# A change to a kernel

A Trainium2 kernel in raw Bass. Each change is traced through the code before it is run; then its result is given, and at the end why.

## The inputs

From the reference program:

~~~python
kernel_name = 'mk_prb_d2_jaxref_r4_d173a2'
~~~

The reference program's inputs, by name, type and shape:

~~~text
L0_attn_x: float32 [8, 512, 256]
L0_attn_Wqkv: float32 [16, 256, 48]
L0_attn_bqkv: float32 [16, 48]
L0_attn_Wout: float32 [256, 256]
L0_attn_bout: float32 [256]
L0_ffn_gate_w: float32 [8, 256]
L0_ffn_gate_b: float32 [8]
L0_ffn_w1: float32 [8, 256, 352]
L0_ffn_b1: float32 [8, 352]
L0_ffn_w3: float32 [8, 256, 352]
L0_ffn_b3: float32 [8, 352]
L0_ffn_w2: float32 [8, 352, 256]
L0_ffn_b2: float32 [8, 256]
L0_ffn_sw1: float32 [256, 352]
L0_ffn_sb1: float32 [352]
L0_ffn_sw3: float32 [256, 352]
L0_ffn_sb3: float32 [352]
L0_ffn_sw2: float32 [352, 256]
L0_ffn_sb2: float32 [256]
L1_attn_Wz: float32 [4, 256, 64]
L1_attn_bz: float32 [4, 64]
L1_attn_Wh: float32 [4, 256, 64]
L1_attn_bh: float32 [4, 64]
L1_attn_Wg: float32 [256, 256]
L1_attn_bg: float32 [256]
L1_ffn_gate: float32 [8, 256]
L1_ffn_corr_bias: float32 [8]
L1_ffn_w1: float32 [8, 128, 128]
L1_ffn_w2: float32 [8, 128, 128]
L1_ffn_fc1_w: float32 [128, 256]
L1_ffn_fc2_w: float32 [256, 128]
L1_ffn_up_w: float32 [1024, 256]
L1_ffn_down_w: float32 [256, 1024]
~~~

## The kernel

This version passes the check below. Parts that the changes do not touch are left out, as marked.

~~~python
from contextlib import ExitStack
import concourse.bass as bass
from concourse import mybir
F32 = mybir.dt.float32
F16 = mybir.dt.float16
BF16 = mybir.dt.bfloat16
I32 = mybir.dt.int32
U32 = mybir.dt.uint32
ALU = mybir.AluOpType
ACT = mybir.ActivationFunctionType
AX = mybir.AxisListType
P = 128
NB, S, D = 8, 512, 256
T = NB * S
DC = D // P
TT = S // P
NH, HD = 16, 16
# ... lines 18 to 21 left out
ETOK = 256
# ... lines 23 to 33 left out
HEAD_TILES = SHARED_TILES - TAIL_TILES
# ... lines 35 to 48 left out
STK, AUG = 96, 97
GH = 4
# ... lines 51 to 53 left out
A_UNITS = (((0, 1, 2, 3), 0), ((0, 1), 1), ((2, 3), 1), ((0,), 2), ((1,), 2), ((2,), 2), ((3,), 2),
# ... lines 55 to 68 left out
class Carried:
    def __init__(self, nc, ctx):
        def sb(name, shape, dt=F32):
            return ctx.enter_context(nc.sbuf_tensor(name, shape, dt))
# ... lines 73 to 92 left out
        self.sem = ctx.enter_context(nc.semaphore(name))
        self.per = per_step
    def at(self, step, n=None):
        v = step * self.per + (self.per if n is None else n)
        return max(v, 0) if isinstance(v, int) else v
# ... lines 98 to 104 left out
def mix_phase(nc, x, w, dram, consts, route, carried):
    with ExitStack() as ctx:
        def sb(name, shape, dt=F32):
            return ctx.enter_context(nc.sbuf_tensor(name, shape, dt))
        def ps(name, shape, dt=F32):
            return ctx.enter_context(nc.psum_tensor(name, shape, dt))
        def sig(name, per):
            return Signal(nc, ctx, name, per)
        identf, identb, ones_b, tri, iota8 = (consts[k] for k in ("identf", "identb", "ones_b", "tri", "iota8"))
        mask_qk = consts["mask_qk"]
        wqkv32 = carried.wqkv32
        wout32 = carried.second[:, 0:2 * DC * D].bitcast(F32).rearrange("p (c n) -> p c n", c=DC)
        gate32 = sb("gate32", [P, DC, E])
        wqkv_hi, wqkv_lo = (sb(f"wqkv_{k}", [P, DC, 3 * D], F16) for k in ("hi", "lo"))
        wout_hi, wout_lo = (sb(f"wout_{k}", [P, DC, D], F16) for k in ("hi", "lo"))
        gate_hi, gate_lo = (sb(f"gate_{k}", [P, DC, E], F16) for k in ("hi", "lo"))
# ... lines 121 to 136 left out
        qk_hi, qk_lo = (sb(f"qk_{k}", [P, 4, S], F16) for k in ("hi", "lo"))
        q32 = carried.turned[:, 0:2, :, :, :].rearrange("p a b c n -> p (a b c n)").bitcast(F32).rearrange("p (m s) -> p m s", m=2)
        q_stack = sb("q_stack", [AUG, 2, NH, S], F16)
        k_stack = sb("k_stack", [AUG, 2, NH, S], F16)
        v_aug = sb("v_aug", [P, 2, TT, NH, VW])
        neg_max = sb("neg_max", [P, 2, 32], F16)
        max_rows = sb("max_rows", [P, 2, 32], F16)
        p32 = sb("p32", [P, 2, GH, PCOLS])
        o_cols = sb("o_cols", [P, 2, S])
        ones16 = o_cols[:, 1, 0:S // 2].bitcast(F16)
        row_sum = sb("row_sum", [P, 2, TT, GH])
# ... lines 148 to 164 left out
        bank = [ps(f"bank{i}", [P, 512]) for i in range(8)]
        w_loaded = sig("w_loaded", 16 * 8)
        w_hi = sig("w_hi", 3)
# ... lines 168 to 171 left out
        stacks_cleared = [sig(f"stacks_cleared{u}", 2) for u in range(2)]
# ... lines 173 to 184 left out
        qk_psum = sig("qk_psum", 4)
        q32_s = sig("q32_s", 2)
        qk_hi_s = sig("qk_hi_s", 4)
        q_lo_s = sig("q_lo_s", 2)
        k_lo_s = sig("k_lo_s", 2)
# ... lines 190 to 195 stand in the diff
        lg_shifted = sig("lg_shifted", 2)
        ex_s = sig("ex_s", 1)
        rt = sig("rt", 20)
        rank_psum = sig("rank_psum", 1)
        a_psum = sig("a_psum", AU)
# ... lines 201 to 221 left out
        w2_32 = qk_lo[:, :, :].rearrange("p a s -> p (a s)").bitcast(F32)[:, 0:len(HT) * D].rearrange("p (m n) -> p m n", m=len(HT))
        s_bank, a_bank, out_bank, turn = bank[0:3], bank[3:5], bank[5], bank[6:8]
        first_x, first_q, first_k, first_v = (bank[0], bank[1]), (bank[2], bank[3]), (bank[4], bank[1]), (bank[5], bank[6])
        last_t, last_out = (bank[0], bank[1]), (bank[2], bank[3])
# ... lines 226 to 229 left out
        def group(s):
            return s // GH + LEAD
        block = ctx.enter_context(nc.Block())
        @block.sync
        def _(sp):
            sp.dma_start(gate32[:, :, :], w["gate0"].rearrange("(c p) n -> p c n", p=P)).then_inc(w_loaded.sem, 16)
            sp.dma_start(wout32, w["wout"].rearrange("(c p) n -> p c n", p=P)).then_inc(w_loaded.sem, 16)
            sp.dma_start(bqk[:, :], w["bqk"]).then_inc(w_loaded.sem, 16)
            sp.dma_start(bv_row[:, :], w["bv"].partition_broadcast(P)).then_inc(w_loaded.sem, 16)
            sp.dma_start(bout_row[:, :], w["bout"].partition_broadcast(P)).then_inc(w_loaded.sem, 16)
            sp.dma_start(gateb_row[:, :], w["gate_b"].partition_broadcast(P)).then_inc(w_loaded.sem, 16)
            sp.dma_start(carried.bias[:, :], w["b13"][0]).then_inc(w_loaded.sem, 16)
            sp.dma_start(shared_b2_row[:, :], w["b2"][0, 0].partition_broadcast(P)).then_inc(w_loaded.sem, 16)
            def load_x(b):
                sp.wait_ge(xb_ready.sem, xb_ready.at(b - 1))
                sp.dma_start(xr[:, :, :], rows(x, b)).then_inc(x_loaded.sem, 16)
            def store_xn(b):
                sp.wait_ge(xn_ready.sem, xn_ready.at(b))
                sp.dma_start(rows(dram["xn"], b), xn[:, :, :]).then_inc(xn_stored.sem, 16)
            def store_xT(b):
                sp.wait_ge(xT_lo_s.sem, xT_lo_s.at(b))
                for k, of in enumerate((xT_hi, xT_lo)):
                    for h in range(2):
                        sp.dma_start(dram["xnT"][2 * b + h][:, k], of[:, :, h * ETOK:(h + 1) * ETOK]).then_inc(xT_stored.sem, 16)
            def load_shared():
# ... lines 255 to 260 left out
                sp.wait_ge(qk_stored.sem, qk_stored.at(2 * NB - 1))
# ... lines 262 to 264 left out
                for n in range(2):
                    sp.dma_start(carried.turned[:, n], turned_tile(dram["xnT"], n)).then_inc(turned_loaded[n].sem, 16)
            def store_x1(b):
                sp.wait_ge(x1_ready.sem, x1_ready.at(b))
                sp.dma_start(rows(dram["x1"], b), x1[:, :, :]).then_inc(x1_stored.sem, 16)
            def store_hi(b, half):
                hi_rows = dram["qk_hi"].rearrange("(a m p) s -> p m a s", a=2, p=P)[:, half]
                hi_tile = qk_hi[:, :, :].rearrange("p (a m) s -> p m a s", a=2)[:, half]
                sp.wait_ge(qk_hi_s.sem, qk_hi_s.at(b, 2 * half + 2))
                sp.dma_start(hi_rows, hi_tile).then_inc(qk_stored.sem, 16)
            def load_stacks(b, half):
                u, heads = b % 2, slice(half * NH // 2, (half + 1) * NH // 2)
                lo_rows = dram["qk_lo"].rearrange("(a m p) s -> p m a s", a=2, p=P)[:, half]
                lo_tile = qk_lo[:, :, :].rearrange("p (a m) s -> p m a s", a=2)[:, half]
# ... lines 279 to 291 stand in the diff
            def fetch_heads(u, heads, fetched):
                hi, lo = (dram[k].rearrange("(a h d) s -> a d h s", a=2, d=HD)[:, :, heads, :] for k in ("qk_hi", "qk_lo"))
                for r, (q, k) in enumerate(((hi, hi), (hi, lo), (lo, hi))):
                    sp.dma_start(q_stack[HD * r:HD * r + HD, u, heads, :], q[0]).then_inc(fetched.sem, 16)
                    sp.dma_start(k_stack[HD * r:HD * r + HD, u, heads, :], k[1]).then_inc(fetched.sem, 16)
            sp.wait_ge(filled.sem, filled.at(0))
            for u in range(2):
# ... lines 299 to 305 stand in the diff
                if half == 0:
                    store_xT(0)
            store_xn(1)
            for b in range(NB):
                if b + 2 < NB:
                    load_x(b + 2)
# ... lines 312 to 326 left out
                if b == 0:
                    tail = dram["y_routed"][(USED_TILES - SHARED_TILES) * ETOK:ROUTED_TILES * ETOK, :].rearrange("(p c) d -> p c d", p=P)
# ... lines 329 to 336 left out
        def _(pool):
# ... lines 338 to 341 left out
            def clear(stack, u):
                words = stack[0:STK, u, :, :].rearrange("p h s -> p (h s)").bitcast(F32)
                pool.memset(words, 0.0).then_inc(stacks_cleared[u].sem, 1)
# ... lines 345 to 349 left out
            def x_bias(b):
                pool.wait_ge(x1_ready.sem, x1_ready.at(b - 3))
                pool.wait_ge(xn_ready.sem, xn_ready.at(b))
                pool.tensor_tensor(xb[:, b % 3, :, :], xr[:, :, :], bout_row[:, :].unsqueeze(1).to_broadcast([P, TT, D]),
                                   ALU.add).then_inc(xb_ready.sem, 1)
            def q_low(b, m):
                pool.wait_ge(qk_hi_s.sem, qk_hi_s.at(b, 2 * m + 1))
                pool.tensor_tensor(qk_lo[:, m, :], q32[:, m, :], qk_hi[:, m, :], ALU.subtract).then_inc(q_lo_s.sem, 1)
            def causal(s, part):
                pool.wait_ge(p_exp.sem, p_exp.at(s, part + 2))
                p = p32[:, s // GH % 2, s % GH, :]
                diagonal = (p[:, 0:8 * P].rearrange("p (k c) -> p k c", k=2)[:, :, 0:P],
                            p[:, 7 * P:9 * P].rearrange("p (k c) -> p k c", k=2))[part]
                pool.affine_select(out=diagonal, in_=diagonal, pattern=[[0, 2], [1, P]], compare_op=ALU.is_ge,
                                   fill=0.0, base=0, channel_multiplier=-1).then_inc(p_masked.sem, 1)
# ... lines 365 to 383 stand in the diff
                for n in range(U):
                    at = U * h + n
                    if n == 0:
                        causal(s, 1)
                    if n == 2 and s + 1 < NB * NH:
                        causal(s + 1, 0)
                    if b + 1 < NB:
                        if at - 3 in AT_Q:
                            q_low(b + 1, AT_Q.index(at - 3))
                    if b + 2 < NB:
                        if at == AT_RSTD:
                            inverse_std(b + 2)
                        if at == AT_XB:
                            x_bias(b + 2)
        @block.scalar
# ... lines 399 to 407 stand in the diff
                act.wait_ge(xT_stored.sem, xT_stored.at(b - 1))
                act.activation(xT_hi[:, c, :], of[:, :], ACT.Copy).then_inc(xT_hi_s.sem, 1)
            def q_scaled(b, m, of):
                act.wait_ge(qk_psum.sem, qk_psum.at(b, 2 * m + 1))
                act.wait_ge(q_lo_s.sem, q_lo_s.at(b - 1, m + 1))
                act.activation(q32[:, m, :], of[:, :], ACT.Identity, bias=bq[:, m:m + 1],
                               scale=HD ** -0.5).then_inc(q32_s.sem, 1)
            def q_high(b, m):
                act.wait_ge(q32_s.sem, q32_s.at(b, m + 1))
                act.wait_ge(qk_stored.sem, qk_stored.at(2 * (b - 1) + m))
                act.activation(qk_hi[:, m, :], q32[:, m, :], ACT.Copy).then_inc(qk_hi_s.sem, 1)
            def k_high(b, m, of):
                act.wait_ge(qk_psum.sem, qk_psum.at(b, 2 * m + 2))
                act.activation(qk_hi[:, 2 + m, :], of[:, :], ACT.Identity, bias=bqk[:, 2 + m:3 + m]).then_inc(qk_hi_s.sem, 1)
# ... lines 422 to 424 left out
            def out_high(b, c, of):
                act.wait_ge(oT_psum.sem, oT_psum.at(b, c + 1))
                act.wait_ge(proj_psum.sem, proj_psum.at(b - 1))
                act.activation(oT_hi[:, c, :], of[:, :], ACT.Copy).then_inc(oT_hi_s.sem, 1)
            def exps(s, n):
                act.wait_ge(s_psum.sem, s_psum.at(s, n + 1))
                if n == 0 and s % GH == 0:
                    act.wait_ge(pv_done.sem, pv_done.at(s // GH - 2))
                cols = slice(*P_COLS[n])
                act.activation(p32[:, s // GH % 2, s % GH, cols], s_bank[n][:, 0:cols.stop - cols.start],
                               ACT.Exp).then_inc(p_exp.sem, 1)
            def load_max(g, quarters):
                b, h0 = g // NG, GH * (g % NG)
                act.wait_ge(max_rows_s.sem, max_rows_s.at(g))
                for q in quarters:
                    to = q_stack[STK:AUG, b % 2, h0:h0 + GH, :].rearrange("o h (t q c) -> o q h t c", t=TT, q=4)[:, q]
                    of = max_rows[32 * q:32 * q + GH * TT, g % 2, :]
                    act.dma_start(to.rearrange("o h t c -> o (h t) c"), of).then_inc(max_loaded[g % 2].sem, 16)
            def out_copy(g):
                act.wait_ge(pv_done.sem, pv_done.at(g))
                act.wait_ge(o_turned.sem, o_turned.at(g - 2))
                act.activation(o_cols[:, g % 2, :], out_bank[:, :], ACT.Copy).then_inc(o_copied.sem, 1)
            def split_shared(n):
                loads = shared_in_loaded if n < 2 else shared_out_loaded
                act.wait_ge(loads.sem, loads.at(0))
                if n < 2:
                    act.activation(carried.w13_hi[:, n, :], w13_32[n], ACT.Copy).then_inc(w_hi.sem, 1)
                elif n == 2:
                    act.activation(carried.w2_hi[:, 0:2, :], w2_32[:, 0:2, :], ACT.Copy).then_inc(w_hi.sem, 1)
                else:
# ... lines 455 to 465 stand in the diff
            for n in range(U):
                exps(0, n)
            for s in range(NB * NH):
                b, h = s // NH, s % NH
                for n in range(U):
                    at = U * h + n
                    if s + 1 < NB * NH:
                        exps(s + 1, n)
                    if at % (U * GH) in AT_MAX and LEAD < group(s) <= GROUPS:
                        load_max(group(s) - 1, AT_MAX[at % (U * GH)])
                    if s >= GH and at % (U * GH) == AT_COPY:
                        out_copy(s // GH - 1)
# ... lines 478 to 489 left out
                            router_exp(b + 1)
                    elif at - 28 in AT_SHARED:
                        split_shared(AT_SHARED.index(at - 28))
            out_copy(GROUPS - 1)
            for c in range(DC):
# ... lines 495 to 503 stand in the diff
            def norm_stats(b, tiles):
                dve.wait_ge(x_loaded.sem, x_loaded.at(b))
                for t in tiles:
                    st = dve.bn_stats(stats[:, t, :], xr[:, t, :])
                if tiles[-1] < TT - 1:
# ... lines 509 to 516 left out
            def normalise(b, tiles):
                dve.wait_ge(dve_ln.sem, dve_ln.at(b))
                dve.wait_ge(rstd_s.sem, rstd_s.at(b))
                dve.wait_ge(xT_psum.sem, xT_psum.at(b - 1))
                dve.wait_ge(xn_stored.sem, xn_stored.at(b - 1))
                for t in tiles:
                    st = dve.tensor_scalar(xn[:, t, :], xr[:, t, :], mv[:, t, 0:1], rstd[:, t:t + 1],
                                           ALU.subtract, ALU.mult)
                if tiles[-1] == TT - 1:
                    st.then_inc(xn_ready.sem, 1)
            def x_low(b, c, of):
                dve.wait_ge(xT_hi_s.sem, xT_hi_s.at(b, c + 1))
                dve.tensor_tensor(xT_lo[:, c, :], of[:, :], xT_hi[:, c, :], ALU.subtract).then_inc(xT_lo_s.sem, 1)
            def k_low(b, m, of):
                dve.wait_ge(qk_hi_s.sem, qk_hi_s.at(b, 2 * m + 2))
                dve.scalar_tensor_tensor(qk_lo[:, 2 + m, :], of[:, :], bqk[:, 2 + m:3 + m], qk_hi[:, 2 + m, :],
                                         ALU.add, ALU.subtract).then_inc(k_lo_s.sem, 1)
            def v_bias(b, g, of):
# ... lines 535 to 537 left out
                dve.tensor_tensor(v_aug[:, b % 2, 2 * g:2 * g + 2, :, 0:HD],
                                  of[:, :].rearrange("p (t h d) -> p t h d", t=2, d=HD),
                                  bv_row[:, :].rearrange("p (h d) -> p h d", d=HD).unsqueeze(1).to_broadcast([P, 2, NH, HD]),
# ... lines 541 to 598 left out
            def divide(i):
# ... lines 600 to 602 left out
                sums = out_bank[:, :].rearrange("p (t h d) -> p t h d", t=TT, h=GH)
                dve.reciprocal(row_sum[:, i % 2, :, :], sums[:, :, :, HD]).then_inc(o_sum.sem, 1)
                dve.wait_ge(o_sum.sem, o_sum.at(i))
                dve.tensor_tensor(o_rows[:, b % 2, :, g * GH * HD:(g + 1) * GH * HD].rearrange("p t (h d) -> p t h d", h=GH),
                                  sums[:, :, :, 0:HD],
                                  row_sum[:, i % 2, :, :].unsqueeze(3).to_broadcast([P, TT, GH, HD]),
                                  ALU.mult).then_inc(o_ready.sem, 1)
            def out_low(b, c, of):
                dve.wait_ge(oT_hi_s.sem, oT_hi_s.at(b, c + 1))
                dve.tensor_tensor(oT_lo[:, c, :], of[:, :], oT_hi[:, c, :], ALU.subtract).then_inc(oT_lo_s.sem, 1)
            def residual(b, g, of):
                dve.wait_ge(x1_stored.sem, x1_stored.at(b - 1))
                dve.wait_ge(proj_psum.sem, proj_psum.at(b, g + 1))
                dve.tensor_tensor(x1[:, 2 * g:2 * g + 2, :], of[:, :].rearrange("p (t n) -> p t n", t=2),
                                  xb[:, b % 3, 2 * g:2 * g + 2, :], ALU.add).then_inc(x1_ready.sem, 1)
            def maxima(g, i):
                heads, j = A_UNITS[i]
# ... lines 620 to 622 left out
                dve.tensor_reduce(neg_max[:, g % 2, 0:GH * TT].rearrange("p (h t) -> p h t", t=TT)[:, heads[0]:heads[-1] + 1, j],
                                  a_bank[c % 2][:, 0:len(heads) * w].rearrange("p (x w) -> p x w", w=w), AX.X,
# ... lines 625 to 629 left out
            def split_shared(n):
                dve.wait_ge(w_hi.sem, w_hi.at(1, n + 1))
# ... lines 632 to 635 left out
                else:
                    rows = slice(0, HT[2][1])
# ... lines 638 to 640 left out
            normalise(0, range(TT))
            dve.wait_ge(w_hi.sem, 1)
            dve.tensor_tensor(wqkv_lo[:, :, :], wqkv32, wqkv_hi[:, :, :], ALU.subtract).then_inc(w_lo.sem, 1)
            for c in range(DC):
                x_low(0, c, first_x[c])
            dve.wait_ge(w_loaded.sem, w_loaded.at(0))
            dve.tensor_scalar(bq[:, :], bqk[:, 0:2], HD ** -0.5, None, ALU.mult).then_inc(bq_scaled.sem, 1)
            dve.wait_ge(w_hi.sem, 2)
# ... lines 649 to 666 stand in the diff
                    at, i = U * h + n, U * (s % GH) + n
                    if group(s) < GROUPS:
                        if i < AU:
                            maxima(group(s), i)
                        else:
                            turn_maxima(group(s))
# ... lines 673 to 677 left out
                    if s >= 2 * GH and i == AT_DIVIDE:
                        divide(s // GH - 2)
# ... lines 680 to 684 left out
                    if b + 1 < NB:
                        if at - 2 in AT_X_T:
                            x_low(b + 1, AT_X_T.index(at - 2), turn_x[AT_X_T.index(at - 2)])
                        if at - 2 in AT_K:
                            k_low(b + 1, AT_K.index(at - 2), turn_k[AT_K.index(at - 2)])
# ... lines 690 to 695 left out
                    if b + 2 < NB:
                        if at in AT_STATS:
                            norm_stats(b + 2, halves[AT_STATS.index(at)])
                        if at in AT_NORM:
                            normalise(b + 2, range(AT_NORM.index(at), AT_NORM.index(at) + 1))
            divide(GROUPS - 2)
            divide(GROUPS - 1)
            for c in range(DC):
                out_low(NB - 1, c, last_t[c])
            for g in range(2):
# ... lines 706 to 711 stand in the diff
                if b >= 1 and c == 0:
                    pe.wait_ge(v_ready.sem, v_ready.at(b - 1))
                elif b >= 1:
                    pe.wait_ge(lg_shifted.sem, lg_shifted.at(b - 1))
                for t in range(TT):
                    mm = pe.transpose(to[:, t * P:(t + 1) * P], xn[:, t, c * P:(c + 1) * P], identf[:, :])
                mm.then_inc(xT_psum.sem, 1)
            def q_products(b, m, to):
# ... lines 720 to 725 left out
                cols = slice(m * P, (m + 1) * P)
                three_products(pe, to[:, :], lambda c: wqkv_hi[:, c, cols], lambda c: wqkv_lo[:, c, cols],
                               lambda c: xT_hi[:, c, :], lambda c: xT_lo[:, c, :], range(DC)).then_inc(qk_psum.sem, 1)
            def k_products(b, m, to):
# ... lines 730 to 733 left out
                cols = slice((2 + m) * P, (3 + m) * P)
                three_products(pe, to[:, :], lambda c: wqkv_hi[:, c, cols], lambda c: wqkv_lo[:, c, cols],
                               lambda c: xT_hi[:, c, :], lambda c: xT_lo[:, c, :], range(DC)).then_inc(qk_psum.sem, 1)
            def v_products(b, g, to):
                if b >= 1 and g == 0:
                    pe.wait_ge(q32_s.sem, q32_s.at(b))
                elif b >= 1:
                    pe.wait_ge(k_lo_s.sem, k_lo_s.at(b))
                for t in (2 * g, 2 * g + 1):
                    tok = slice(t * P, (t + 1) * P)
                    mm = three_products(pe, to[:, (t % 2) * D:(t % 2 + 1) * D],
# ... lines 745 to 747 left out
            def logits(b):
                pe.wait_ge(v_ready.sem, v_ready.at(b, 1))
                for t in range(TT):
                    tok = slice(t * P, (t + 1) * P)
                    mm = three_products(pe, turn_lg[:, t * E:(t + 1) * E], lambda c: xT_hi[:, c, tok], lambda c: xT_lo[:, c, tok],
                                        lambda c: gate_hi[:, c, :], lambda c: gate_lo[:, c, :], range(DC))
                mm.then_inc(lg_psum.sem, 1)
            def rank_sums(b):
                if b + 1 < NB:
                    pe.wait_ge(q32_s.sem, q32_s.at(b + 1, 1))
# ... lines 758 to 761 left out
            def scores_q(g, i):
                b, h0, c = g // NG, GH * (g % NG), AU * g + i
                u, to = b % 2, a_bank[c % 2]
                if i == 0 and g == 0:
                    pe.wait_ge(first_heads_loaded.sem, first_heads_loaded.at(0))
# ... lines 767 to 771 left out
                heads, j = A_UNITS[i]
                w = (j + 1) * P
                for at, h in enumerate(heads):
                    pe.matmul(to[:, at * w:(at + 1) * w], q_stack[0:STK, u, h0 + h, j * P:(j + 1) * P],
                              k_stack[0:STK, u, h0 + h, 0:w], start=at == 0, stop=False)
                diagonal = to[:, 0:len(heads) * w].rearrange("p (x w) -> p x w", w=w)[:, :, j * P:w]
                pe.matmul(diagonal, identb[:, :], mask_qk[:, 0:len(heads), :], start=False, stop=True).then_inc(a_psum.sem, 1)
            def scores_k(s, n):
                b, h = s // NH, s % NH
                u, to = b % 2, s_bank[n]
                if n == 0 and h % GH == 0:
                    g = s // GH
# ... lines 784 to 786 left out
                if n < 2:
                    mm = pe.matmul(to[:, 0:S - n * P], k_stack[0:AUG, u, h, n * P:(n + 1) * P], q_stack[0:AUG, u, h, n * P:S],
                                   start=True, stop=True)
                else:
                    pe.matmul(to[:, 0:P], k_stack[0:AUG, u, h, 3 * P:S], q_stack[0:AUG, u, h, 3 * P:S], start=True, stop=True)
                    mm = pe.matmul(to[:, P:3 * P], k_stack[0:AUG, u, h, 2 * P:3 * P], q_stack[0:AUG, u, h, 2 * P:S],
                                   start=True, stop=True)
                mm.then_inc(s_psum.sem, 1)
            def values(g, ks):
                b = g // NG
                if 0 in ks:
# ... lines 798 to 800 left out
                    pe.wait_ge(p_masked.sem, p_masked.at(GH * g + GH - 1))
                for k in ks:
                    for h in range(GH):
                        mm = pe.matmul(out_bank[VW * h:VW * (h + 1), k * P:S], v_aug[:, b % 2, k, GH * (g % NG) + h, :],
# ... lines 805 to 807 left out
            def turn_out(g):
                pe.wait_ge(o_copied.sem, o_copied.at(g))
                for j in range(TT):
                    cols = slice(j * P, (j + 1) * P)
                    mm = pe.transpose(out_bank[:, cols], o_cols[:, g % 2, cols], identf[:, :])
                mm.then_inc(o_turned.sem, 1)
            def out_transposes(b, c, to):
# ... lines 815 to 819 left out
                for t in range(TT):
                    mm = pe.transpose(to[:, t * P:(t + 1) * P], o_rows[:, b % 2, t, c * P:(c + 1) * P], identf[:, :])
                mm.then_inc(oT_psum.sem, 1)
            def out_products(b, g, to):
                if g == 0:
                    pe.wait_ge(oT_lo_s.sem, oT_lo_s.at(b))
                for t in (2 * g, 2 * g + 1):
                    tok = slice(t * P, (t + 1) * P)
                    mm = three_products(pe, to[:, (t % 2) * D:(t % 2 + 1) * D],
# ... lines 829 to 836 stand in the diff
                k_products(0, m, first_k[m])
            for g in range(2):
# ... lines 839 to 844 stand in the diff
                    scores_q(g, i)
            for n in range(U):
                scores_k(0, n)
            for s in range(NB * NH):
                b, h = s // NH, s % NH
                for n in range(U):
                    at, i = U * h + n, U * (s % GH) + n
                    if s + 1 < NB * NH:
# ... lines 853 to 855 left out
                    if s >= GH:
                        if i in AT_VALUES:
                            values(s // GH - 1, AT_VALUES[i])
                    if s >= 2 * GH and i == AT_TURN:
                        turn_out(s // GH - 2)
# ... lines 861 to 886 left out
def constants(nc, ctx, w, carried):
    def sb(name, shape, dt=F32):
        return ctx.enter_context(nc.sbuf_tensor(name, shape, dt))
    c = {"identf": sb("identf", [P, P]), "identb": sb("identb", [P, P], BF16), "ones_b": sb("ones_b", [P, P], BF16),
         "tri": sb("tri", [P, P], BF16), "iota8": sb("iota8", [P, E]),
         "mask_qk": sb("mask_qk", [P, TT, P], BF16),
         "eps_col": sb("eps_col", [P, TT])}
    with ExitStack() as own:
# ... lines 895 to 900 left out
        def _(sp):
# ... lines 902 to 904 left out
        def _(pool):
# ... lines 906 to 921 left out
class Front:
    def __init__(self, nc, ctx):
        def sb(name, shape, dt=F32):
            return ctx.enter_context(nc.sbuf_tensor(name, shape, dt))
        def sig(name, per):
            return Signal(nc, ctx, name, per)
        self.minus_half = sb("l1_minus_half", [P, TT])
        self.nothing = sb("nothing", [P, TT])
# ... lines 930 to 955 left out
def experts_phase(nc, w, dram, consts, route, packed, front, carried):
# ... lines 957 to 960 left out
    with ExitStack() as ctx:
        def sb(name, shape, dt=F32):
            return ctx.enter_context(nc.sbuf_tensor(name, shape, dt))
        def sig(name, per):
            return Signal(nc, ctx, name, per)
# ... lines 966 to 1002 left out
        bank = [ctx.enter_context(nc.psum_tensor(f"xbank{i}", [P, 512], F32)) for i in range(8)]
# ... lines 1004 to 1072 left out
        def _(sp):
# ... lines 1074 to 1079 left out
            def load_biases(e, u):
                sp.dma_start(b13[:, u, :], row(w["b13"], e)).then_inc(b_loaded.sem, 16)
                for half in range(HALF):
                    if is_int(e, 0):
                        of = dram["x1"][(HEAD_TILES - 1) * ETOK + half * P:(HEAD_TILES - 1) * ETOK + (half + 1) * P, :]
                    else:
                        of = row(w["b2"], e)[0].partition_broadcast(P)
                    sp.dma_start(b2[:, u, half, :], of).then_inc(b_loaded.sem, 16)
# ... lines 1088 to 1104 left out
            def load_turned(n, tile, read):
                sp.wait_ge(gu_psum.sem, gu_psum.at(read))
                sp.dma_start(turned[:, n % TURNED], turned_tile(dram["xnT"], tile)).then_inc(turned_loaded[n % TURNED].sem, 16)
            def store(i, to, at):
                sp.wait_ge(y_ready.sem, y_ready.at(i))
                sp.dma_start(to[bass.ds(at * ETOK, ETOK), :].rearrange("(t p) d -> p t d", p=P), y[:, :, :]).then_inc(y_stored.sem, 16)
# ... lines 1111 to 1141 left out
            def last(e, u, first):
                if is_int(e, 0):
# ... lines 1144 to 1148 left out
                    sp.dma_start(front.x2[:, 0, :, :], token_rows(dram["y"])).then_inc(front.x2_base.sem, 16)
            def prologue():
                sp.dma_start(turned[:, 2], turned_tile(dram["xnT"], 2)).then_inc(turned_loaded[2].sem, 16)
# ... lines 1152 to 1157 left out
        def _(pool):
# ... lines 1159 to 1221 left out
        def _(act):
            def split_in(e, u, c, first):
                act.wait_ge(e_loaded.sem, e_loaded.at(e - 1))
                act.wait_ge(gu_psum.sem, gu_psum.at(first, 0))
                act.activation(w13_hi[u][:, c, :], w13_32[:, u, c, :], ACT.Copy).then_inc(e_hi.sem, 1)
            def split_out(e, u, first):
                act.wait_ge(y_psum.sem, y_psum.at(first, 0))
                act.activation(w2_hi[u][:, 0:2, :], w2_32[:, u, 0:2, :], ACT.Copy).then_inc(e_hi.sem, 1)
                act.activation(w2_hi[u][0:HT[2][1], 2, :], w2_32[0:HT[2][1], u, 2, :], ACT.Copy).then_inc(e_hi.sem, 1)
            def x_part(i):
                act.wait_ge(gT_psum.sem, gT_psum.at(i - (HEAD_TILES - 1)))
                act.wait_ge(gu_psum.sem, gu_psum.at(i, 0))
                act.activation(xT_hi[:, :, :], bank[3][:, :].rearrange("p (c t) -> p c t", c=DC), ACT.Copy).then_inc(gT_hi_s.sem, 1)
            def new_expert(e, u):
                act.wait_ge(b_loaded.sem, b_loaded.at(e))
            def bias1(i, bias, m):
                M = HT[m][1]
                act.wait_ge(gu_psum.sem, gu_psum.at(i, m + 1))
                act.activation(a1[0:M, m, :], bank[m][0:M, 0:ETOK], ACT.Identity, bias=bias[0:M, m:m + 1]).then_inc(a1_s.sem, 1)
# ... lines 1241 to 1246 left out
            def pack_part(n):
                cols = bass.ds(n * PACK_PART, PACK_PART)
                act.wait_ge(pack_loaded.sem, pack_loaded.at(n))
                act.activation(pack_hi[:, cols], pack32[:, cols], ACT.Copy).then_inc(pack_hi_s.sem, 1)
# ... lines 1251 to 1273 left out
            def tail(i, u):
                for c in range(DC):
                    act.wait_ge(front.xT_psum.sem, front.xT_psum.at(0, c + 1))
                    act.activation(front.xT_hi[:, c, :], front_bank[c][:, :], ACT.Copy).then_inc(front.xT_hi_s.sem, 1)
            def prologue():
                act.activation(identh[:, :], identf[:, :], ACT.Copy).then_inc(identh_s.sem, 1)
# ... lines 1280 to 1287 left out
        def _(dve):
# ... lines 1289 to 1431 left out
            def table():
                n = ROUTED_SLOTS // P
                dve.wait_ge(table_psum.sem, 1)
                dve.tensor_scalar(tokens[:, :], bank[0][:, 0:n], float(T // 2), None, ALU.add).then_inc(tokens_s.sem, 1)
# ... lines 1436 to 1438 left out
        def _(pe):
# ... lines 1440 to 1524 left out
def layer1_phase(nc, w, dram, consts, route, packed, front, carried, out):
    w_hi, w_lo = packed
    with ExitStack() as ctx:
        def sb(name, shape, dt=F32):
            return ctx.enter_context(nc.sbuf_tensor(name, shape, dt))
        def sig(name, per):
            return Signal(nc, ctx, name, per)
# ... lines 1532 to 1539 left out
        minus_half, nothing, minus_mean, shift = front.minus_half, front.nothing, front.minus_mean, front.shift
# ... lines 1541 to 1573 left out
        bank = [ctx.enter_context(nc.psum_tensor(f"ybank{i}", [P, 512], F32)) for i in range(8)]
# ... lines 1575 to 1583 left out
        lg_psum = sig("l1_lg_psum", 1)
# ... lines 1585 to 1651 left out
        def _(sp):
# ... lines 1653 to 1655 left out
            def next_rows(b, u):
                sp.wait_ge(x2_sum.sem, x2_sum.at(b - 1, 1))
                sp.nop(nofuse=True)
                sp.dma_start(base[:, :, :], rows(dram["y"], b)).then_inc(x2_base.sem, 16)
# ... lines 1660 to 1662 left out
            def step(b, u, before, more):
# ... lines 1664 to 1666 left out
                sp.dma_start(dram["wT"], wT[:, :]).then_inc(wT_stored.sem, 16)
# ... lines 1668 to 1670 left out
                sp.dma_start(w_bc[:, :, :], dram["wT"].partition_broadcast(P)).then_inc(w_bc_loaded.sem, 16)
# ... lines 1672 to 1679 left out
        def _(pool):
# ... lines 1681 to 1712 left out
        def _(act):
            act.wait_ge(loaded.sem, loaded.at(0))
            act.wait_ge(neg_bz_s.sem, 1)
            def normalise(b, u):
                act.wait_ge(rstd_s.sem, rstd_s.at(b))
                for t in range(TT):
                    ins = act.activation(xn[:, t, :], x2[:, u, t, :], ACT.Identity, bias=shift[:, t:t + 1], scale=rstd[:, t:t + 1])
                ins.then_inc(xn_ready.sem, 1)
            def x_high(b):
                for c in range(DC):
                    act.wait_ge(xT_psum.sem, xT_psum.at(b, c + 1))
                    act.wait_ge(u_psum.sem, u_psum.at(b - 1, NU))
                    act.activation(xT_hi[:, c, :], ring(f"x{c}")[:, :], ACT.Copy).then_inc(xT_hi_s.sem, 1)
# ... lines 1726 to 1741 left out
            def up_high(b, n):
                wait_up_square(act, b, n)
                act.wait_ge(d_psum.sem, d_psum.at(b - 1, n + 1))
                act.activation(up_hi[:, n, :], up_sq[:, n, :], ACT.Copy).then_inc(up_hi_s.sem, 1)
            def step(b, u, before, more):
# ... lines 1747 to 1750 left out
                act.activation(lat_hi[:, :], ring("lat")[:, :], ACT.Copy).then_inc(lat_hi_s.sem, 1)
# ... lines 1752 to 1759 left out
                act.activation(wT[:, :], ring("wT")[0:E, :], ACT.Copy).then_inc(wT_s.sem, 1)
# ... lines 1761 to 1765 left out
                for c in range(DC):
                    act.wait_ge(hT_s.sem, hT_s.at(b, c + 1))
                    act.activation(hT_hi[:, c, :], hT[:, c, :], ACT.Copy).then_inc(hT_hi_s.sem, 1)
# ... lines 1769 to 1783 left out
                for e in range(E):
                    act.wait_ge(he_sq_s.sem, he_sq_s.at(b, e + 1))
                    act.wait_ge(comb_psum.sem, comb_psum.at(b - 1, e + 1))
                    act.activation(he_hi[:, e, :], he_sq[:, e % EB, :], ACT.Copy).then_inc(he_hi_s.sem, 1)
                if more:
                    x_high(b + 1)
                for c in range(DC):
                    act.wait_ge(gh_s.sem, gh_s.at(b, c + 1))
                    act.wait_ge(out_psum.sem, out_psum.at(b - 1))
                    act.activation(gh_hi[:, c, :], gs[:, c, :], ACT.Copy).then_inc(gh_hi_s.sem, 1)
                act.wait_ge(comb_psum.sem, comb_psum.at(b))
                act.activation(comb_hi[:, :], comb_bank[:, :], ACT.Copy).then_inc(comb_hi_s.sem, 1)
            pipeline(act, step, lambda b, u: None)
        @block.vector
        def _(dve):
# ... lines 1799 to 1957 left out
        def _(pe):
# ... lines 1959 to 1969 left out
            def up(b, n):
# ... lines 1971 to 1982 left out
                from_x(ring(f"u{n}")[:, :], "up", slice(n * P, (n + 1) * P)).then_inc(u_psum.sem, 1)
# ... lines 1984 to 2028 left out
            def step(b, u, before, more):
                if not before:
                    logits(b)
                from_x(ring("lat")[:, :], "fc1", slice(0, LAT)).then_inc(lat_psum.sem, 1)
                from_x(ring("z0")[:, :], "wz", slice(0, P)).then_inc(z_psum.sem, 1)
                pe.wait_ge(sc_s.sem, sc_s.at(b))
                from_x(ring("h0")[:, :], "wh", slice(0, P)).then_inc(h_psum.sem, 1)
                pe.wait_ge(lat_lo_s.sem, lat_lo_s.at(b))
                from_x(ring("z1")[:, :], "wz", slice(P, D)).then_inc(z_psum.sem, 1)
                pe.wait_ge(keep_s.sem, keep_s.at(b, 1))
                from_x(ring("h1")[:, :], "wh", slice(P, D)).then_inc(h_psum.sem, 1)
# ... lines 2040 to 2085 left out
def build(nc, ins, out):
    with ExitStack() as ctx:
        def sb(name, shape, dt=F32):
            return ctx.enter_context(nc.sbuf_tensor(name, shape, dt))
        carried = Carried(nc, ctx)
        consts = constants(nc, ctx, ins, carried)
        dram = {"x1": nc.dram_tensor("x1_dram", (T, D), F32).ap(),
                "xn": nc.dram_tensor("xn_dram", (T, D), F32).ap(),
                "xnT": nc.dram_tensor("xnT_dram", (T // ETOK, P, 2, DC, ETOK), F16).ap(),
                "qk_hi": nc.dram_tensor("qk_hi_dram", (2 * D, S), F16).ap(),
                "qk_lo": nc.dram_tensor("qk_lo_dram", (2 * D, S), F16).ap(),
                "y": nc.dram_tensor("y_dram", (T, D), F32).ap(),
                "y_routed": nc.dram_tensor("y_routed_dram", (ROUTED_TILES * ETOK, D), F32).ap(),
                "wT": nc.dram_tensor("wT_dram", (E, S), F32).ap()}
# ... lines 2100 to 2153 left out
~~~

## The check

Each version is built for the chip and then run in the instruction-level simulator with its race detector on. The run must end, and the outputs must be finite and agree with the reference within bounds. A version can fail by a data race, a semaphore race, a deadlock, NaN or inf, wrong values, a read of memory that it has not written, or a refusal by the build. The simulator fills memory that was never written with NaN and refuses most reads of bytes that still belong to an earlier tile.

## Change 1, to the kernel above

~~~diff
--- before.py
+++ after.py
@@ -190,6 +190,7 @@
         qk_stored = sig("qk_stored", 32)
         stacks_loaded = [sig(f"stacks_loaded{h}", 96) for h in range(2)]
         first_heads_loaded = sig("first_heads_loaded", 96)
+        rest_cleared = sig("rest_cleared", 1)
         v_psum = sig("v_psum", 2)
         v_ready = sig("v_ready", 2)
         lg_psum = sig("lg_psum", 1)
@@ -279,13 +280,18 @@
                 sp.wait_ge(q_lo_s.sem, q_lo_s.at(b, half + 1))
                 sp.wait_ge(k_lo_s.sem, k_lo_s.at(b, half + 1))
                 sp.dma_start(lo_rows, lo_tile).then_inc(qk_stored.sem, 16)
+                if b == 0 and half == 0:
+                    load_x(1)
                 sp.wait_ge(qk_stored.sem, qk_stored.at(2 * b + half))
                 if b >= 2:
                     sp.wait_ge(s_psum.sem, s_psum.at((b - 2) * NH + heads.stop - 1))
                 else:
                     sp.wait_ge(stacks_cleared[b].sem, stacks_cleared[b].at(0))
                 if b == 0 and half == 0:
-                    fetch_heads(u, slice(0, GH), first_heads_loaded)
+                    for r, k in enumerate(("qk_hi", "qk_hi", "qk_lo")):
+                        of = dram[k].rearrange("(a h d) s -> a d h s", a=2, d=HD)[0, :, 0:GH, :]
+                        sp.dma_start(q_stack[HD * r:HD * r + HD, 0, 0:GH, :], of).then_inc(first_heads_loaded.sem, 16)
+                    sp.wait_ge(rest_cleared.sem, rest_cleared.at(0))
                     fetch_heads(u, slice(GH, 2 * GH), stacks_loaded[half])
                 else:
                     fetch_heads(u, heads, stacks_loaded[half])
@@ -299,7 +305,6 @@
                 sp.dma_start(k_stack[STK:AUG, u, :, :],
                              ones16[STK:AUG, :].unsqueeze(1).to_broadcast([1, NH, S])).then_inc(ones_filled.sem, 16)
             store_xn(0)
-            load_x(1)
             for half in range(2):
                 store_hi(0, half)
                 load_stacks(0, half)
@@ -365,19 +370,19 @@
             inverse_std(0)
             pool.wait_ge(w_lo.sem, 1)
             clear(k_stack, 0)
+            q_low(0, 0)
             pool.wait_ge(w_loaded.sem, w_loaded.at(0))
             pool.wait_ge(xT_lo_s.sem, xT_lo_s.at(0))
             pool.tensor_tensor(bout_row[:, :], bout_row[:, :], shared_b2_row[:, :], ALU.add).then_inc(filled.sem, 1)
             pool.wait_ge(filled.sem, filled.at(1, 1))
             x_bias(0)
-            q_low(0, 0)
             pool.memset(v_aug[:, :, :, :, HD:HD + 1], 1.0).then_inc(v_filled.sem, 1)
             pool.memset(v_aug[:, :, :, :, HD + 1:VW], 0.0).then_inc(v_filled.sem, 1)
             q_low(0, 1)
             inverse_std(1)
-            x_bias(1)
             clear(q_stack, 1)
             clear(k_stack, 1)
+            x_bias(1)
             causal(0, 0)
             for s in range(NB * NH):
                 b, h = s // NH, s % NH
@@ -399,9 +404,6 @@
         def _(act):
             act.wait_ge(wqkv_loaded.sem, wqkv_loaded.at(0))
             act.activation(wqkv_hi[:, :, :], wqkv32, ACT.Copy).then_inc(w_hi.sem, 1)
-            act.wait_ge(w_loaded.sem, w_loaded.at(0))
-            act.activation(gate_hi[:, :, :], gate32[:, :, :], ACT.Copy).then_inc(w_hi.sem, 1)
-            act.activation(wout_hi[:, :, :], wout32, ACT.Copy).then_inc(w_hi.sem, 1)
             def x_high(b, c, of):
                 act.wait_ge(xT_psum.sem, xT_psum.at(b, c + 1))
                 act.wait_ge(lg_psum.sem, lg_psum.at(b - 1))
@@ -455,11 +457,19 @@
                     act.activation(carried.w2_hi[0:HT[2][1], 2, :], w2_32[0:HT[2][1], 2, :], ACT.Copy).then_inc(w_hi.sem, 1)
             for c in range(DC):
                 x_high(0, c, first_x[c])
+            act.wait_ge(w_loaded.sem, w_loaded.at(0))
+            act.activation(gate_hi[:, :, :], gate32[:, :, :], ACT.Copy).then_inc(w_hi.sem, 1)
+            act.activation(wout_hi[:, :, :], wout32, ACT.Copy).then_inc(w_hi.sem, 1)
             act.wait_ge(bq_scaled.sem, 1)
             for m in range(2):
                 q_scaled(0, m, first_q[m])
                 q_high(0, m)
                 k_high(0, m, first_k[m])
+            act.wait_ge(qk_stored.sem, qk_stored.at(0))
+            act.wait_ge(stacks_cleared[0].sem, stacks_cleared[0].at(0))
+            for r, k in enumerate(("qk_hi", "qk_lo", "qk_hi")):
+                of = dram[k].rearrange("(a h d) s -> a d h s", a=2, d=HD)[1, :, 0:GH, :]
+                act.dma_start(k_stack[HD * r:HD * r + HD, 0, 0:GH, :], of).then_inc(first_heads_loaded.sem, 16)
             router_exp(0)
             for g in range(LEAD):
                 load_max(g, range(4))
@@ -495,9 +505,9 @@
                 out_high(NB - 1, c, last_t[c])
         @block.vector
         def _(dve):
-            def clear(stack, u):
-                words = stack[0:STK, u, :, :].rearrange("p h s -> p (h s)").bitcast(F32)
-                dve.memset(words, 0.0).then_inc(stacks_cleared[u].sem, 1)
+            def clear_first(heads, signal):
+                words = q_stack[0:STK, 0, heads, :].rearrange("p h s -> p (h s)").bitcast(F32)
+                dve.memset(words, 0.0).then_inc(signal.sem, 1)
             dve.memset(run[:, 0, :], 0.0).then_inc(cleared.sem, 1)
             dve.memset(neg_max[:, :, :], 0.0).then_inc(cleared.sem, 1)
             dve.wait_ge(cleared.sem, cleared.at(0))
@@ -649,18 +659,19 @@
             dve.tensor_tensor(gate_lo[:, :, :], gate32[:, :, :], gate_hi[:, :, :], ALU.subtract).then_inc(w_lo.sem, 1)
             dve.wait_ge(w_hi.sem, 3)
             dve.tensor_tensor(wout_lo[:, :, :], wout32, wout_hi[:, :, :], ALU.subtract).then_inc(w_lo.sem, 1)
-            clear(q_stack, 0)
-            for m in range(2):
-                k_low(0, m, first_k[m])
+            clear_first(slice(0, GH), stacks_cleared[0])
+            k_low(0, 0, first_k[0])
+            clear_first(slice(GH, NH), rest_cleared)
+            k_low(0, 1, first_k[1])
             for g in range(2):
                 v_bias(0, g, first_v[g])
             router_shift(0)
             norm_stats(1, range(TT))
-            normalise(1, range(TT))
             for g in range(LEAD):
                 for i in range(AU):
                     maxima(g, i)
                 turn_maxima(g)
+            normalise(1, range(TT))
             for s in range(NB * NH):
                 b, h = s // NH, s % NH
                 for n in range(U):
@@ -706,6 +717,9 @@
                 residual(NB - 1, g, last_out[g])
         @block.tensor
         def _(pe):
+            def keep_busy(to, n):
+                for _ in range(n):
+                    pe.matmul(to[:, :], identb[:, :], mask_qk[:, :, :].rearrange("p t c -> p (t c)"), start=True, stop=True)
             def x_transposes(b, c, to):
                 if c == 0:
                     pe.wait_ge(xn_ready.sem, xn_ready.at(b))
@@ -829,8 +843,10 @@
                                         lambda c: oT_hi[:, c, tok], lambda c: oT_lo[:, c, tok],
                                         lambda c: wout_hi[:, c, :], lambda c: wout_lo[:, c, :], range(DC))
                 mm.then_inc(proj_psum.sem, 1)
+            keep_busy(bank[7], 14)
             for c in range(DC):
                 x_transposes(0, c, first_x[c])
+            keep_busy(bank[7], 6)
             pe.wait_ge(w_lo.sem, 1)
             for m in range(2):
                 q_products(0, m, first_q[m])
@@ -839,6 +855,8 @@
                 v_products(0, g, first_v[g])
             pe.wait_ge(w_lo.sem, 3)
             logits(0)
+            pe.wait_ge(q32_s.sem, q32_s.at(0, 1))
+            keep_busy(bank[2], 10)
             pe.wait_ge(ones_filled.sem, ones_filled.at(0))
             for g in range(LEAD):
                 for i in range(AU):
~~~

### Trace

1. The diff in order:
 - new semaphore `rest_cleared` (1 per step).
 - SP `load_stacks`: `load_x(1)` moves in; first heads fetch only q; a wait on `rest_cleared`.
 - SP prologue: `load_x(1)` removed.
 - Pool prologue: `q_low(0, 0)` earlier, `x_bias(1)` after both clears of slot 1.
 - Act: gate and wout splits after `x_high`; three k DMAs into `k_stack` heads 0..3, counted on `first_heads_loaded`.
 - DVE: `clear_first` splits the `q_stack` clear; `normalise(1)` follows the lead maxima.
 - PE: `keep_busy` in bank 7 (14 and 6 times) and bank 2 (10 times, behind `q32_s`).

2. Do the weight splits keep their counts? Act increments `w_hi` for wqkv, gate, wout in that order still. DVE waits 1, runs wqkv_lo and `x_low`, then `w_loaded`, `bq`, then 2 and 3. `x_high(0, c)` needs `xT_psum` only, because `lg_psum.at(-1)` is 0, and PE transposes need `xn_ready`, which DVE gives before its first `w_hi` wait. `bq_scaled` comes before DVE waits for 2, and Act passes its two splits on `w_loaded` alone. There is no cycle. `split_shared` waits on 3+n+1, which still counts after these three.

3. Pool's `q_low(0, 0)` waits `qk_hi_s` = 1. That needs Act `q_scaled(0,0)`, hence `qk_psum` 1, which needs PE past `w_lo` 1. DVE's path there needs only `inverse_std(0)` from Pool, earlier on Pool's queue. `q_lo_s.at(-1, 1)` = -2+2·0+1, clamped to 0. Nothing shown in that chain waits on the later `bout_row` add or `x_bias(0)`. SP's `filled.at(0)` is one per-step total, whereas the add is the one beyond it (`filled.at(1, 1)`), so SP is not held by the move.

4. SP trip b=0, half=0: `store_hi` waits `qk_hi_s` 2, then `q_lo_s` 1 and `k_lo_s` 1, and stores lo. Then `load_x(1)` waits `xb_ready` 1 from `x_bias(0)`, which needs `xn_ready` 1, `w_loaded` and `xT_lo_s`; none depends on a later SP item. `x_bias(0)` follows `xn_ready`, so overwriting `xr` is ordered after `normalise(0)`. DVE's `norm_stats(1)` waits `x_loaded` for the new data. DVE's `k_low(0,0)` precedes it, so SP can arrive.

5. `first_heads_loaded`: 3 DMAs on SP plus 3 on Act, each 16, total 96, and PE waits for 96. As the Trainium skill's DMA page has it, only the full increment of each DMA means data landed; 96 is reached only with all six complete, whichever queue leads. The operands: q rows take hi, hi, lo with index 0; k rows take hi, lo, hi with index 1. The old pairs `(hi, hi), (hi, lo), (lo, hi)` give the same. Rows a·256+m·128+p with m=0 cover heads 0..7 of both, so heads 0..3 are in the stored half.

6. Does Act read DRAM before it is written? `act.wait_ge(qk_stored.sem, qk_stored.at(0))` is 32: hi and lo of half 0. `store_hi(0, 1)` is issued only after SP itself has seen 32, so no third store can make up the count. Act has issued `k_high(0, 1)` already, so the stall blocks nothing that the stores of half 0 need. Act also waits `stacks_cleared[0]` = 2: Pool's `k_stack` clear and DVE's `clear_first` of heads 0..3.

7. WAR on DRAM: `store_hi(1, 0)` overwrites what Act's DMAs read. SP waits `qk_hi_s.at(1, 2)`; Act's `q_high(1)` follows PE's `qk_psum` of b=1; PE issued that after its wait for 96. The reads are therefore finished first.

8. Clears. `stacks_cleared[0]` gets one from Pool, one from DVE: 2. `rest_cleared` gets 1, covering heads 4..15. SP waits for it before heads 4..7, and the same SP queue issues heads 8..15 later. DVE's second clear needs only `k_low(0,0)` before it, which waits `qk_hi_s` 2. Rows 48..95 of the later heads are zeroed before the fetch that `stacks_loaded` counts. Head slices are contiguous, so the flattened F32 view is valid, and a memset of SBUF is legal for DVE.

9. Can `normalise(1)` after the maxima form a cycle? Maxima need `a_psum`, from `scores_q`, which needs the first heads, `ones_filled` and the later heads' loads. For half 1 SP needs `q_lo_s` 2, given by Pool's `q_low(0, 1)` ahead of `x_bias(1)`, and `k_lo_s` 2, given before. `store_xn(1)`, which needs `xn_ready` 2, stands after both halves. `x_bias(1)` needs `xn_ready` 2; nothing after it on Pool (`causal(0, 0)`) is needed by the lead maxima. `inverse_std(1)` precedes it, and its input `norm_stats(1)` precedes the maxima. `load_x(2)` still waits `xb_ready` 2, so `xr` stays intact for both readers. `v_filled` memsets precede `q_low(0, 1)`, so `v_bias` is reached. The waits inside lines 767 to 771 are left out.

10. `keep_busy` operands: `identb` [128,128] BF16 and `mask_qk` as [128,512] BF16, 512 fp32 columns, one bank: within the PSUM page's limit. Both constants are written in the constants block, before this phase's block; the writers are in left-out lines, and no new wait guards the early read. Bank 7 has no earlier reader in the prologue: x uses 0,1, q 2,3, k 4,1, v 5,6. Later groups there come from PE itself, in program order, and start afresh.

11. Bank 2: `first_q[0]` is read by `q_scaled(0, 0)` alone, which makes `q32_s` 1 on completion; PE waits `at(0, 1)` = 1. Act's second read is of bank 3, while `k_low` reads banks 4 and 1. No engine shares bank 2 with these matmuls. `scores_k(0, 2)` later writes it with `start=True` from PE.

12. Weighing: no cycle, no short count and no unordered access follows from the printed lines. The riskiest new access is Act's DMA into `k_stack` from DRAM, closed by `qk_stored.at(0)` and `stacks_cleared[0].at(0)`. What remains open is the early read of the constants, ordered by the end of their block. The forecast is a pass.

Verdict before the run: it passes the check (chance of passing: 85 in 100).

### Result

The version passed the check.

## Why change 1 passed

A near version failed with a data race:

~~~text
PsumBankConflict: PSUM bank conflict (core 0): DVE READ(bank7) and the earlier PE WRITE(bank7) both use PSUM bank 7, partitions 0-31, and nothing orders them: the earlier instruction is PE instruction #110 and engine DVE is only synchronized with PE instructions through #100.
Prior Instruction I-4388 :  PE Matmult out=[dt.float32@bank7_set:[[512, 128], [1, 512]]] in=[dt.bfloat16@mask_qk_set:[[512, 128], [1, 512]], dt.bfloat16@identb_set:[[128, 128], [1, 128]]] start_tensor_calc=True stop_tensor_calc=True tile_size=(128, 128) tile_position=(0, 0) 
[cut]
~~~

From that version to this one:

~~~diff
--- before.py
+++ after.py
@@ -718,7 +718,7 @@
         @block.tensor
         def _(pe):
-            def keep_busy(n):
+            def keep_busy(to, n):
                 for _ in range(n):
-                    pe.matmul(bank[7][:, :], identb[:, :], mask_qk[:, :, :].rearrange("p t c -> p (t c)"), start=True, stop=True)
+                    pe.matmul(to[:, :], identb[:, :], mask_qk[:, :, :].rearrange("p t c -> p (t c)"), start=True, stop=True)
             def x_transposes(b, c, to):
                 if c == 0:
@@ -844,8 +844,8 @@
                                         lambda c: wout_hi[:, c, :], lambda c: wout_lo[:, c, :], range(DC))
                 mm.then_inc(proj_psum.sem, 1)
-            keep_busy(14)
+            keep_busy(bank[7], 14)
             for c in range(DC):
                 x_transposes(0, c, first_x[c])
-            keep_busy(6)
+            keep_busy(bank[7], 6)
             pe.wait_ge(w_lo.sem, 1)
             for m in range(2):
@@ -856,5 +856,6 @@
             pe.wait_ge(w_lo.sem, 3)
             logits(0)
-            keep_busy(10)
+            pe.wait_ge(q32_s.sem, q32_s.at(0, 1))
+            keep_busy(bank[2], 10)
             pe.wait_ge(ones_filled.sem, ones_filled.at(0))
             for g in range(LEAD):
~~~

It could most easily have broken at the third filler, `keep_busy(bank[2], 10)`, placed after `logits(0)`. In the near version that filler wrote `bank[7]`. The message names a PE matmul on `mask_qk` and `identb`, #110, writing bank 7, while DVE reads bank 7 synchronized only through #100. The gap is ten, the count in `keep_busy(10)`. So #100 is likely the last matmul of `logits(0)`, which carries the `lg_psum` increment, and the DVE read is likely `router_shift(0)`. The message's DVE side is cut, and `turn_lg` is defined in left-out lines.

Here the filler goes to `bank[2]`. The one printed earlier reader of that bank is Act's `q_scaled(0, 0)`. `pe.wait_ge(q32_s.sem, q32_s.at(0, 1))` holds PE until that read has completed, and the next printed user, `scores_k(0, 2)`, comes later on PE.

The fillers of 14 and 6 stay in bank 7, but PE issues them before `logits(0)`, so the increment a reader waits for comes after them.

The rule is in the message and the Trainium skill's PSUM page: two engines on one bank and quadrant must be ordered by a semaphore, whatever the address. The page adds that on the chip two such accesses that overlap in time raise an error and that colliding reads mostly return wrong data, so the near version's fault could matter there (not run).

The trace in hindsight. The forecast was right. Step 11 decided it: it names `q_scaled(0, 0)` as bank 2's reader and `q32_s` 1 as the wait. Step 10 says of bank 7 "Later groups there come from PE itself" and does not ask where `logits(0)` lands or which engine reads it; the near version's message shows a DVE reader of that bank. Step 12 ranked the `k_stack` DMAs as riskiest, while the near run broke in PSUM. Step 10 rested on left-out lines for the writers of `identb` and `mask_qk`, and step 9 on left-out waits. The pass settles both doubts for the simulator only.

To carry over. When filler matmuls are added to a PSUM bank, list every engine that reads that bank before and after the new place in PE's order, and find the wait that covers each; a reader's semaphore from an earlier matmul does not cover fillers issued after it.
